# Edge-bias transpose moved to its own PSUM bank and semaphore, with the VectorE steps of each tile reordered

A Trainium2 kernel in raw Bass, reviewed for correctness before it was run.

## The reference

~~~python
import numpy as np
import jax
import jax.numpy as jnp
def _softmax(x, axis=-1):
    return jax.nn.softmax(x, axis=axis)
def _gelu(x):
    return jax.nn.gelu(x, approximate=True)
def _silu(x):
    return jax.nn.silu(x)
def _sigmoid(x):
    return jax.nn.sigmoid(x)
def _layernorm(x, axis=-1, eps=1e-05):
    m = jnp.mean(x, axis=axis, keepdims=True)
    v = jnp.var(x, axis=axis, keepdims=True)
    return (x - m) / jnp.sqrt(v + eps)
def _scatter_add(tgt, idx, src, axis=0):
    return tgt.at[idx].add(src)
def _segment_sum(src, seg, n):
    return jax.ops.segment_sum(src, seg, n)
kernel_name = 'mk_cond_seq_d1_seqx_r2_fe01f2'
def setup_inputs(seed: int=0):
    np.random.seed(seed)
    _w = jnp.asarray
    def _rec_inputs():
        import jax
        import jax.numpy as jnp
        _rk = jax.random.key(seed)
        x = 1.648e-05 + 1 * jax.random.normal(jax.random.fold_in(_rk, 1), (2, 2048, 512), jnp.float32)
        _lenS = 2048 - jax.random.randint(jax.random.fold_in(_rk, 7), (2,), 0, max(1, 2048 // 4) + 1, jnp.int32)
        _lenS2 = 2048 - jax.random.randint(jax.random.fold_in(_rk, 8), (2,), 0, max(1, 2048 // 4) + 1, jnp.int32)
        cond_1024 = 0.00191187 + 0.999416 * jax.random.normal(jax.random.fold_in(_rk, 11), (2, 512), jnp.float32)
        _validS = jnp.arange(2048)[None, :] < _lenS[:, None]
        _validS2 = jnp.arange(2048)[None, :] < _lenS2[:, None]
        _causal = jnp.tril(jnp.ones((2048, 2048), dtype=bool))
        mask_BxSxSx11_ik0 = jnp.where(jnp.ones((2, 2048, 2048, 11), dtype=bool), 0, 1).astype(jnp.int32)
        return (x, cond_1024, mask_BxSxSx11_ik0)
    x, cond_1024, mask_BxSxSx11_ik0 = _rec_inputs()
    def _L0_cond_setup():
        import jax, jax.numpy as jnp
        import numpy as np
        NONGT = 20
        H = 16
        NEG = -9000000000000000.0
        def _gat_attention(self_feat, cond_adj, label_bias, Wq, bq, Wk, bk, Wout, bout):
            B, N, F = self_feat.shape
            ng = min(NONGT, N)
            dh = F // H
            kv = self_feat[:, :ng]
            qh = (self_feat @ Wq.T + bq).reshape(B, N, H, dh)
            kh = (kv @ Wk.T + bk).reshape(B, ng, H, dh)
            aff = jnp.einsum('bnhd,bmhd->bnhm', qh, kh) * (1.0 / np.sqrt(dh))
            mask = cond_adj[:, :, None, :] > 0
            aff = jnp.where(mask, aff, NEG) + label_bias[:, :, None, :]
            w = jax.nn.softmax(aff, axis=-1)
            out_t = jnp.einsum('bnhm,bmf->bnhf', w, kv)
            out = jnp.einsum('bnhf,hgf->bnhg', out_t, Wout) + bout.reshape(H, F // H)
            return out.reshape(B, N, F)
        def _forward(v, q, adj, W_self, b_self, w_bias, b_bias, Wq, bq, Wk, bk, Wout, bout):
            adj_f = adj.astype(jnp.float32)
            exp_v = v
            row_zero = exp_v.sum(-1) == 0
            q_exp = jnp.where(row_zero[..., None], 0.0, q[:, None, :])
            vcq = jnp.concatenate([exp_v, q_exp], axis=-1)
            self_feat = vcq @ W_self.T + b_self
            output = self_feat
            for d in range(2):
                A = adj_f if d == 0 else jnp.swapaxes(adj_f, 1, 2)
                A = A[:, :, :NONGT, :]
                cond = A.sum(-1)
                vb = A @ w_bias + b_bias
                output = output + _gat_attention(self_feat, cond, vb, Wq[d], bq[d], Wk[d], bk[d], Wout[d], bout[d])
            rel = jax.nn.relu(output)
            return exp_v + rel
        key = jax.random.key(seed)
        ks = jax.random.split(key, 8)
        B, N, L, F, Q = (128, 36, 11, 512, 512)
        IN = F + Q
        s = 0.02
        return {'v': jax.random.normal(ks[0], (B, N, F), jnp.float32), 'q': jax.random.normal(ks[1], (B, Q), jnp.float32), 'adj': jax.random.randint(ks[2], (B, N, N, L), 0, 2, jnp.int32), 'W_self': jax.random.normal(ks[3], (F, IN), jnp.float32) * s, 'b_self': jnp.zeros((F,), jnp.float32), 'w_bias': jax.random.normal(ks[4], (L,), jnp.float32) * s, 'b_bias': jnp.zeros((), jnp.float32), 'Wq': jax.random.normal(ks[5], (2, F, F), jnp.float32) * s, 'bq': jnp.zeros((2, F), jnp.float32), 'Wk': jax.random.normal(ks[6], (2, F, F), jnp.float32) * s, 'bk': jnp.zeros((2, F), jnp.float32), 'Wout': jax.random.normal(ks[7], (2, H, F // H, F), jnp.float32) * s, 'bout': jnp.zeros((2, F), jnp.float32)}
    _L0_cond_all = _L0_cond_setup()
    _L0_cond_in = {k: v for k, v in _L0_cond_all.items() if k in ('W_self', 'b_self', 'w_bias', 'b_bias', 'Wq', 'bq', 'Wk', 'bk', 'Wout', 'bout')}
    del _L0_cond_all
    return {'x': x, 'cond_1024': cond_1024, 'mask_BxSxSx11_ik0': mask_BxSxSx11_ik0, 'L0_cond_W_self': _L0_cond_in['W_self'], 'L0_cond_b_self': _L0_cond_in['b_self'], 'L0_cond_w_bias': _L0_cond_in['w_bias'], 'L0_cond_b_bias': _L0_cond_in['b_bias'], 'L0_cond_Wq': _L0_cond_in['Wq'], 'L0_cond_bq': _L0_cond_in['bq'], 'L0_cond_Wk': _L0_cond_in['Wk'], 'L0_cond_bk': _L0_cond_in['bk'], 'L0_cond_Wout': _L0_cond_in['Wout'], 'L0_cond_bout': _L0_cond_in['bout']}
def reference(x, cond_1024, mask_BxSxSx11_ik0, L0_cond_W_self, L0_cond_b_self, L0_cond_w_bias, L0_cond_b_bias, L0_cond_Wq, L0_cond_bq, L0_cond_Wk, L0_cond_bk, L0_cond_Wout, L0_cond_bout):
    import jax
    import jax.numpy as jnp
    def _L0_cond_ref(v, q, adj, W_self, b_self, w_bias, b_bias, Wq, bq, Wk, bk, Wout, bout):
        import jax, jax.numpy as jnp
        import numpy as np
        NONGT = 20
        H = 16
        NEG = -9000000000000000.0
        def _gat_attention(self_feat, cond_adj, label_bias, Wq, bq, Wk, bk, Wout, bout):
            B, N, F = self_feat.shape
            ng = min(NONGT, N)
            dh = F // H
            kv = self_feat[:, :ng]
            qh = (self_feat @ Wq.T + bq).reshape(B, N, H, dh)
            kh = (kv @ Wk.T + bk).reshape(B, ng, H, dh)
            aff = jnp.einsum('bnhd,bmhd->bnhm', qh, kh) * (1.0 / np.sqrt(dh))
            mask = cond_adj[:, :, None, :] > 0
            aff = jnp.where(mask, aff, NEG) + label_bias[:, :, None, :]
            w = jax.nn.softmax(aff, axis=-1)
            out_t = jnp.einsum('bnhm,bmf->bnhf', w, kv)
            out = jnp.einsum('bnhf,hgf->bnhg', out_t, Wout) + bout.reshape(H, F // H)
            return out.reshape(B, N, F)
        def _forward(v, q, adj, W_self, b_self, w_bias, b_bias, Wq, bq, Wk, bk, Wout, bout):
            adj_f = adj.astype(jnp.float32)
            exp_v = v
            row_zero = exp_v.sum(-1) == 0
            q_exp = jnp.where(row_zero[..., None], 0.0, q[:, None, :])
            vcq = jnp.concatenate([exp_v, q_exp], axis=-1)
            self_feat = vcq @ W_self.T + b_self
            output = self_feat
            for d in range(2):
                A = adj_f if d == 0 else jnp.swapaxes(adj_f, 1, 2)
                A = A[:, :, :NONGT, :]
                cond = A.sum(-1)
                vb = A @ w_bias + b_bias
                output = output + _gat_attention(self_feat, cond, vb, Wq[d], bq[d], Wk[d], bk[d], Wout[d], bout[d])
            rel = jax.nn.relu(output)
            return exp_v + rel
        return _forward(v, q, adj, W_self, b_self, w_bias, b_bias, Wq, bq, Wk, bk, Wout, bout)
    x = _L0_cond_ref(x, cond_1024, mask_BxSxSx11_ik0, L0_cond_W_self, L0_cond_b_self, L0_cond_w_bias, L0_cond_b_bias, L0_cond_Wq, L0_cond_bq, L0_cond_Wk, L0_cond_bk, L0_cond_Wout, L0_cond_bout)
    return x
_drawn_inputs = setup_inputs
def setup_inputs(seed=0):
    import zlib
    import numpy as np
    out = dict(_drawn_inputs(seed))
    spreads = {'L0_cond_b_self': (0.0, 0.1),
     'L0_cond_bq': (0.0, 0.1),
     'L0_cond_bk': (0.0, 0.1),
     'L0_cond_bout': (0.0, 0.1)}
    factors = {}
    for name, (base, spread) in spreads.items():
        noise = np.random.default_rng([zlib.crc32(name.encode()), seed]).standard_normal(out[name].shape)
        drawn = base * np.exp(spread * noise) if base else spread * noise
        out[name] = jnp.asarray(drawn.astype(out[name].dtype))
    for name, factor in factors.items():
        out[name] = (out[name] * factor).astype(out[name].dtype)
    return out
~~~

## The kernel before

This version passed the check below.

~~~python
from contextlib import ExitStack
import concourse.bass as bass
from concourse import mybir
F32 = mybir.dt.float32
F32R = mybir.dt.float32r
I32 = mybir.dt.int32
ALU = mybir.AluOpType
ACT = mybir.ActivationFunctionType
AX_X = mybir.AxisListType.X
P = 128
B = 2
F = 512
H = 16
DH = F // H
NG = 20
ND = 2
L = 11
DM = ND * NG
HM = H * DM
HALF = HM // 2
KC = F // P
TPG = 4
HPG = 3
NB = (H + HPG - 1) // HPG
BK = HPG * DM
BF = HPG * DH
Z_ROW = BK
VB_Z = 2 * DM
VB_K = VB_Z + 4
NEG = -9000000000000000.0
HUGE = 3.0e38
SCALE = float(DH) ** -0.5
C_BSELF = 0
C_BQ = C_BSELF + KC
C_BK = C_BQ + ND * KC
C_Q = C_BK + ND * KC
C_WB = C_Q + KC * B
C_BB = C_WB + L
NCOLS = C_BB + 1
def build(nc, x, xT, x20, adj, wselfT, w1, wqT, wkT, woT, cols, bout, out):
    G = x.shape[0]
    GPB = G // B
    N20 = B * NG
    with ExitStack() as ctx:
        def sb(name, shape, dt=F32):
            return ctx.enter_context(nc.sbuf_tensor(name, shape, dt))
        def sem(name):
            return ctx.enter_context(nc.semaphore(name))
        def sems(name, n):
            return [sem(f"{name}{j}") for j in range(n)]
        wself_sb = sb("wself_sb", [P, 2 * KC, F])
        w1_sb = sb("w1_sb", [P, KC, F])
        wq_sb = sb("wq_sb", [P, ND, KC, F])
        wkwo_sb = sb("wkwo_sb", [P, ND, KC, F])
        cols_sb = sb("cols_sb", [P, NCOLS])
        ident = sb("ident", [P, P])
        ones = sb("ones", [P, P])
        x20_sb = sb("x20_sb", [N20, F])
        vcq = sb("vcq", [P, 2 * KC, N20 + B])
        z20 = sb("z20", [P, N20])
        s20T = sb("s20T", [P, KC, N20 + B + 1])
        keyblk = sb("keyblk", [P, ND * KC, B, 4, NG])
        qc = sb("qc", [P, ND * KC, B + 1])
        ws_hi = sb("ws_hi", [P, KC, F], F32R)
        ws_lo = sb("ws_lo", [P, KC, F], F32R)
        g_hi = sb("g_hi", [P, B, KC, HM], F32R)
        g_lo = sb("g_lo", [P, B, KC, HM], F32R)
        rep = sb("rep", [P, B, HM], F32R)
        rep_f = sb("rep_f", [P, HM])
        vblk = sb("vblk", [P, B, F])
        bout_sb = sb("bout_sb", [B + 1, ND, F])
        m_sb = sb("m_sb", [P, ND * KC, F])
        gc_hi = wq_sb[0:B + 1, 0, :, :].rearrange("p a b -> p (a b)")[:, 0:B * HM]\
            .rearrange("p (b n) -> p b n", b=B)
        gc_lo = wq_sb[0:B + 1, 1, :, :].rearrange("p a b -> p (a b)")[:, 0:B * HM]\
            .rearrange("p (b n) -> p b n", b=B)
        v_sb = w1_sb[0:N20, 0:ND, :]
        crow = w1_sb[0:B + 1, ND, :]
        m_flat = m_sb[:, :, :].rearrange("p a b -> p (a b)")
        logit = m_flat[:, 0:HM]
        expd = m_flat[:, HM:2 * HM]
        wT = m_flat[:, 2 * HM:2 * HM + NB * P]
        outb = m_flat[:, 2 * HM + NB * P:2 * HM + NB * P + 2 * F].rearrange("p (s n) -> p s n", s=2)
        xT_sb = sb("xT_sb", [P, TPG, KC, P])
        xh = sb("xh", [P, TPG, KC, P], F32R)
        xl = sb("xl", [P, TPG, KC, P], F32R)
        x_sb = sb("x_sb", [P, TPG, F])
        rowsum = sb("rowsum", [P, TPG])
        rs_junk = sb("rs_junk", [P, F])
        adj_sb = sb("adj_sb", [P, TPG, L, DM], I32)
        vb = sb("vb", [P, TPG, DM])
        cond = sb("cond", [P, TPG, DM])
        negvb = sb("negvb", [P, TPG, DM])
        cap_next = sb("cap_next", [P, TPG, DM])
        cap = sb("cap", [P, TPG, DM])
        vbn = sb("vbn", [P, TPG, P])
        vbT = sb("vbT", [P, 2, P], F32R)
        mx = sb("mx", [P, H * ND])
        den = sb("den", [P, H * ND])
        rden = sb("rden", [P, H * ND])
        w = sb("w", [P, NB, P])
        def ps(name, shape):
            return ctx.enter_context(nc.psum_tensor(name, shape, F32))
        lgP = ps("lgP", [P, 2, 512])
        outP = [ps("outP0", [P, 512]), ps("outP1", [P, 512])]
        trP = ps("trP", [P, 2, 512])
        auxP = [ps("auxP0", [P, 512]), ps("auxP1", [P, 512])]
        foldP = [lgP[:, 0, :], lgP[:, 1, :], outP[0][:, :], outP[1][:, :]]
        x20_in, cols_in, w1_in, bout_in = sem("x20_in"), sem("cols_in"), sem("w1_in"), sem("bout_in")
        wself_in = sems("wself_in", 2)
        wq_in, wk_in, wo_in = sems("wq_in", ND), sem("wk_in"), sem("wo_in")
        consts_ready, keyblk_zeroed, bout_zeroed = sem("consts_ready"), sem("keyblk_zeroed"), sem("bout_zeroed")
        vbn_set, w_set, vblk_zeroed = sem("vbn_set"), sem("w_set"), sem("vblk_zeroed")
        x20T_done, vcqx_ready, sum20_done, z20_ready, vcq_ready = (
            sem("x20T_done"), sem("vcqx_ready"), sem("sum20_done"), sem("z20_ready"), sem("vcq_ready"))
        s20_done, s20_ready = sem("s20_done"), sem("s20_ready")
        m_done, m_ready = sem("m_done"), sem("m_ready")
        k_done, key_ready, qc_done, qc_ready = sem("k_done"), sem("key_ready"), sem("qc_done"), sem("qc_ready")
        fold_done, fold_hi, fold_lo = sem("fold_done"), sem("fold_hi"), sem("fold_lo")
        v_done, v_ready, crow_done, crow_ready = sem("v_done"), sem("v_ready"), sem("crow_done"), sem("crow_ready")
        vblk_in, rep_in, rep_ready, rep_step = sem("vblk_in"), sem("rep_in"), sem("rep_ready"), sem("rep_step")
        ws_hi_ready, ws_lo_ready = sem("ws_hi_ready"), sem("ws_lo_ready")
        vb01_done, vb01_ready, vbT_ready = sem("vb01_done"), sem("vb01_ready"), sem("vbT_ready")
        xT_in, x_in = sems("xT_in", TPG), sems("x_in", TPG)
        adj_in, adj_used = sem("adj_in"), sem("adj_used")
        xh_ready, xl_ready, rowsum_ready, z_ready = sem("xh_ready"), sem("xl_ready"), sem("rowsum_ready"), sem("z_ready")
        vb_step, vb_ready, cap_ready = sem("vb_step"), sem("vb_ready"), sem("cap_ready")
        lg_done, self_done = sem("lg_done"), sems("self_done", TPG)
        masked, max_ready, shifted, exp_ready = sem("masked"), sem("max_ready"), sem("shifted"), sem("exp_ready")
        den_ready, rden_ready, w_ready = sem("den_ready"), sem("rden_ready"), sem("w_ready")
        tr_done, tr_copied = sem("tr_done"), sem("tr_copied")
        pv_done, fin_ready, stored = sem("pv_done"), sem("fin_ready"), sems("stored", 2)
        W_STEPS = 3
        TR_COPIES = 2
        VB_STEPS = L + 4
        def slot_of(i, k):
            return i + k // TPG, k % TPG
        def free(eng, s, n):
            if not (isinstance(n, int) and n <= 0):
                eng.wait_ge(s, n)
        block = ctx.enter_context(nc.Block())
        @block.sync
        def _(sp):
            sp.dma_start(x20_sb[:, :], x20).then_inc(x20_in, 16)
            sp.dma_start(cols_sb[:, :], cols).then_inc(cols_in, 16)
            for half in range(2):
                sp.dma_start(wself_sb[:, half * KC:(half + 1) * KC, :],
                             wselfT[half * F:(half + 1) * F, :].rearrange("(c p) n -> p c n", p=P))\
                    .then_inc(wself_in[half], 16)
            sp.dma_start(w1_sb[:, :, :], w1.rearrange("(c p) n -> p c n", p=P)).then_inc(w1_in, 16)
            for d in range(ND):
                sp.dma_start(wq_sb[:, d, :, :], wqT[d].rearrange("(c p) n -> p c n", p=P)).then_inc(wq_in[d], 16)
            for d in range(ND):
                sp.dma_start(wkwo_sb[:, d, :, :], wkT[d].rearrange("(c p) n -> p c n", p=P)).then_inc(wk_in, 16)
            sp.dma_start(adj_sb[:, :, :, :], adj[0]).then_inc(adj_in, 16)
            for k in range(2):
                sp.dma_start(xT_sb[:, k, :, :], xT[0, k]).then_inc(xT_in[k], 16)
                sp.dma_start(x_sb[:, k, :], x[0, k]).then_inc(x_in[k], 16)
            sp.wait_ge(bout_zeroed, 1)
            sp.dma_start(bout_sb[B:B + 1, :, :], bout).then_inc(bout_in, 16)
            sp.wait_ge(k_done, 1)
            for d in range(ND):
                sp.dma_start(wkwo_sb[:, d, :, :], woT[d].rearrange("(c p) n -> p c n", p=P)).then_inc(wo_in, 16)
            for k in range(2, TPG):
                sp.dma_start(xT_sb[:, k, :, :], xT[0, k]).then_inc(xT_in[k], 16)
                sp.dma_start(x_sb[:, k, :], x[0, k]).then_inc(x_in[k], 16)
            sp.wait_ge(fold_hi, KC * (KC + 1))
            sp.wait_ge(fold_lo, KC * (KC + 1))
            sp.wait_ge(rep_ready, 2)
            for b in range(B):
                for r, src in enumerate((gc_hi[b:b + 1, b, :], gc_lo[b:b + 1, b, :],
                                         gc_hi[B:B + 1, b, :], gc_lo[B:B + 1, b, :])):
                    sp.dma_start(rep[VB_Z + r:VB_Z + r + 1, b, :].bitcast(F32), src).then_inc(rep_in, 16)
            sp.wait_ge(v_ready, ND)
            sp.wait_ge(vblk_zeroed, 1)
            for b in range(B):
                for d in range(ND):
                    for j in range(HPG):
                        r = slice(j * DM + d * NG, j * DM + (d + 1) * NG)
                        sp.dma_start(vblk[r, b, :].rearrange("p (h n) -> p h n", n=DH)[:, j::HPG, :],
                                     v_sb[b * NG:(b + 1) * NG, d, :].rearrange("p (h n) -> p h n", n=DH)[:, j::HPG, :])\
                            .then_inc(vblk_in, 16)
            sp.wait_ge(crow_ready, 2)
            for b in range(B):
                sp.dma_start(vblk[Z_ROW:Z_ROW + 1, b, :], crow[b:b + 1, :]).then_inc(vblk_in, 16)
                sp.dma_start(vblk[Z_ROW + 1:Z_ROW + 2, b, :], crow[B:B + 1, :]).then_inc(vblk_in, 16)
            def turn(i, last):
                if not last:
                    sp.wait_ge(adj_used, i + 1)
                    sp.dma_start(adj_sb[:, :, :, :], adj[i + 1]).then_inc(adj_in, 16)
                for k in range(TPG):
                    if not last:
                        sp.wait_ge(xl_ready, TPG * i + k + 1)
                        sp.dma_start(xT_sb[:, k, :, :], xT[i + 1, k]).then_inc(xT_in[k], 16)
                    sp.wait_ge(fin_ready, TPG * i + k + 1)
                    sp.dma_start(out[i, k], outb[:, k % 2, :]).then_inc(stored[k % 2], 16)
                    if not last:
                        sp.dma_start(x_sb[:, k, :], x[i + 1, k]).then_inc(x_in[k], 16)
            turn(0, False)
            with sp.Fori(1, G - 1) as i:
                turn(i, False)
            turn(G - 1, True)
            for s in range(2):
                sp.wait_ge(stored[s], 16 * G * TPG // 2)
        @block.tensor
        def _(pe):
            def mm(o, a, b, start, stop):
                return nc.tensor.matmul(o, a, b, start=start, stop=stop, skip_group_check=True)
            pe.wait_ge(x20_in, 16)
            pe.wait_ge(consts_ready, 3)
            for c in range(KC):
                last = nc.tensor.transpose(auxP[0][:, c * N20:(c + 1) * N20], x20_sb[:, c * P:(c + 1) * P],
                                           ident[0:N20, 0:N20])
            last.then_inc(x20T_done, 1)
            pe.wait_ge(vcqx_ready, 2)
            for c in range(KC):
                last = mm(auxP[1][:, 0:N20], ones[:, :], vcq[:, c, 0:N20], c == 0, c == KC - 1)
            last.then_inc(sum20_done, 1)
            pe.wait_ge(vcq_ready, 2)
            pe.wait_ge(wself_in[0], 16)
            pe.wait_ge(wself_in[1], 16)
            for f in range(KC):
                for c in range(2 * KC):
                    last = mm(trP[:, 0, f * 64:f * 64 + N20 + B], wself_sb[:, c, f * P:(f + 1) * P],
                              vcq[:, c, :], c == 0, c == 2 * KC - 1)
            last.then_inc(s20_done, 1)
            pe.wait_ge(w1_in, 16)
            for d in range(ND):
                pe.wait_ge(wq_in[d], 16)
                for c in range(KC):
                    n = d * KC + c
                    if n >= 4:
                        pe.wait_ge(m_ready, n - 3)
                    for f in range(KC):
                        last = mm(foldP[n % 4], wq_sb[:, d, f, c * P:(c + 1) * P], w1_sb[:, f, :], f == 0, f == KC - 1)
                    last.then_inc(m_done, 1)
            pe.wait_ge(s20_ready, 3)
            pe.wait_ge(wk_in, 16 * ND)
            for d in range(ND):
                for c in range(KC):
                    n = d * KC + c
                    for f in range(KC):
                        last = mm(trP[:, 1, n * N20:(n + 1) * N20], wkwo_sb[:, d, f, c * P:(c + 1) * P],
                                  s20T[:, f, 0:N20], f == 0, f == KC - 1)
            last.then_inc(k_done, 1)
            for d in range(ND):
                for c in range(KC):
                    n = d * KC + c
                    for f in range(KC):
                        last = mm(auxP[0][:, n * 4:n * 4 + B + 1], wq_sb[:, d, f, c * P:(c + 1) * P],
                                  s20T[:, f, N20:N20 + B + 1], f == 0, f == KC - 1)
            last.then_inc(qc_done, 1)
            for f in range(KC):
                last = nc.tensor.transpose(auxP[1][0:B + 1, f * P:(f + 1) * P], s20T[:, f, N20:N20 + B + 1], ident[:, :])
            last.then_inc(crow_done, 1)
            pe.wait_ge(m_ready, ND * KC)
            pe.wait_ge(key_ready, 4)
            pe.wait_ge(qc_ready, 2)
            n = 0
            for c in range(KC):
                for ic in range(KC + 1):
                    if n >= 4:
                        pe.wait_ge(fold_hi, n - 3)
                        pe.wait_ge(fold_lo, n - 3)
                    for d in range(ND):
                        if ic < KC:
                            o, a = foldP[n % 4], m_sb[:, d * KC + c, ic * P:(ic + 1) * P]
                        else:
                            o, a = foldP[n % 4][0:B + 1], qc[:, d * KC + c, :]
                        o = o[:, 0:B * 4 * DM].rearrange("p (b h n) -> p b h n", b=B, h=4)[:, :, :, d * NG:(d + 1) * NG]
                        last = mm(o, a, keyblk[:, d * KC + c, :, :, :], d == 0, d == 1)
                    last.then_inc(fold_done, 1)
                    n += 1
            pe.wait_ge(wo_in, 16 * ND)
            pe.wait_ge(crow_ready, 2)
            for d in range(ND):
                for f in range(KC):
                    last = mm(auxP[d][0:N20, :], s20T[:, f, 0:N20], wkwo_sb[:, d, f, :], f == 0, f == KC - 1)
                last.then_inc(v_done, 1)
            pe.wait_ge(vb_ready, 1)
            pe.wait_ge(z_ready, 2)
            for k in range(2):
                last = nc.tensor.transpose(trP[:, 1, k * P:(k + 1) * P], vbn[:, k, :], ident[:, :])
            last.then_inc(vb01_done, 1)
            def logits(i, k, b, first=False):
                t = TPG * i + k
                pe.wait_ge(xh_ready, t + 1)
                pe.wait_ge(xl_ready, t + 1)
                free(pe, masked, t)
                if not first:
                    free(pe, vbT_ready, t - 1)
                s = k % TPG
                for c in range(KC):
                    for a, g in ((xh, g_hi), (xh, g_lo), (xl, g_hi)):
                        for h in range(2):
                            mm(lgP[:, h, 0:HALF], a[:, s, c, :], g[:, b, c, h * HALF:(h + 1) * HALF],
                               c == 0 and a is xh and g is g_hi, False)
                for h in range(2):
                    last = mm(lgP[:, h, 0:HALF], vbT[0:VB_K, k % 2, :], rep[0:VB_K, b, h * HALF:(h + 1) * HALF],
                              False, True)
                last.then_inc(lg_done, 1)
            def self_rows(i, k, first=False):
                t = TPG * i + k
                if not first:
                    free(pe, fin_ready, t - 1)
                s = k % TPG
                for c in range(KC):
                    for a, g in ((xh, ws_hi), (xh, ws_lo), (xl, ws_hi)):
                        last = mm(outP[k % 2][:, :], a[:, s, c, :], g[:, c, :],
                                  c == 0 and a is xh and g is ws_hi, False)
                last.then_inc(self_done[s], 1)
            def turned(i, k, ahead, end):
                t = TPG * i + k
                pe.wait_ge(w_ready, W_STEPS * t + W_STEPS)
                free(pe, tr_copied, TR_COPIES * t)
                if not end:
                    free(pe, vbT_ready, t)
                for e in range(NB):
                    last = nc.tensor.transpose(trP[:, e // 4, (e % 4) * P:(e % 4 + 1) * P], w[:, e, :], ident[:, :])
                if ahead:
                    i2, s2 = slot_of(i, k + 2)
                    pe.wait_ge(vb_ready, i2 + 1)
                    pe.wait_ge(z_ready, t + 3)
                    last = nc.tensor.transpose(trP[:, 1, 2 * P:3 * P], vbn[:, s2, :], ident[:, :])
                last.then_inc(tr_done, 1)
            def values(i, k, b):
                t = TPG * i + k
                pe.wait_ge(tr_copied, TR_COPIES * t + TR_COPIES)
                for e in range(NB):
                    n = min(BF, F - e * BF)
                    last = mm(outP[k % 2][:, e * BF:e * BF + n], wT[:, e * P:(e + 1) * P],
                              vblk[:, b, e * BF:e * BF + n], False, e == NB - 1)
                last.then_inc(pv_done, 1)
            pe.wait_ge(ws_hi_ready, 1)
            pe.wait_ge(ws_lo_ready, 1)
            pe.wait_ge(fold_hi, KC * (KC + 1))
            pe.wait_ge(fold_lo, KC * (KC + 1))
            pe.wait_ge(rep_in, 16 * 4 * B)
            pe.wait_ge(vb01_ready, 1)
            logits(0, 0, 0, first=True)
            self_rows(0, 0, first=True)
            pe.wait_ge(vblk_in, 16 * (B * ND * HPG + 2 * B))
            def turn(i, last):
                b = i // GPB
                for k in range(TPG):
                    more = not (last and k == TPG - 1)
                    if more:
                        i1, _ = slot_of(i, k + 1)
                        logits_next = (i, k + 1) if k + 1 < TPG else (i + 1, 0)
                        logits(*logits_next, logits_next[0] // GPB)
                    turned(i, k, not (last and k >= TPG - 2), last and k == TPG - 1)
                    if more:
                        self_rows(*logits_next)
                    values(i, k, b)
            turn(0, False)
            with pe.Fori(1, G - 1) as i:
                turn(i, False)
            turn(G - 1, True)
        @block.scalar
        def _(act):
            def split_hi(i, k):
                i2, s = slot_of(i, k)
                act.wait_ge(xT_in[s], 16 * i2 + 16)
                free(act, self_done[s], i2)
                nc.scalar.activation(xh[:, s, :, :], xT_sb[:, s, :, :], ACT.Copy).then_inc(xh_ready, 1)
                act.wait_ge(x_in[s], 16 * i2 + 16)
                free(act, rowsum_ready, TPG * i + k)
                nc.scalar.activation(rs_junk[:, :], x_sb[:, s, :], ACT.Copy,
                                     accum_out=rowsum[:, s:s + 1]).then_inc(rowsum_ready, 1)
            act.wait_ge(wself_in[0], 16)
            nc.scalar.activation(ws_hi[:, :, :], wself_sb[:, 0:KC, :], ACT.Copy).then_inc(ws_hi_ready, 1)
            for n in range(ND * KC):
                act.wait_ge(m_done, n + 1)
                nc.scalar.activation(m_sb[:, n, :], foldP[n % 4], ACT.Copy).then_inc(m_ready, 1)
            split_hi(0, 0)
            split_hi(0, 1)
            n = 0
            for c in range(KC):
                for ic in range(KC + 1):
                    act.wait_ge(fold_done, n + 1)
                    if ic < KC:
                        o, a = g_hi[:, :, ic, :], foldP[n % 4]
                    else:
                        o, a = gc_hi, foldP[n % 4][0:B + 1]
                    nc.scalar.activation(o[:, :, c * 4 * DM:(c + 1) * 4 * DM].bitcast(F32R),
                                         a[:, 0:B * 4 * DM].rearrange("p (b n) -> p b n", b=B),
                                         ACT.Copy, scale=SCALE).then_inc(fold_hi, 1)
                    n += 1
            for d in range(ND):
                act.wait_ge(v_done, d + 1)
                nc.scalar.activation(v_sb[:, d, :], auxP[d][0:N20, :], ACT.Copy).then_inc(v_ready, 1)
            act.wait_ge(vb01_done, 1)
            nc.scalar.activation(vbT[:, :, :], trP[:, 1, 0:2 * P].rearrange("p (s n) -> p s n", s=2), ACT.Copy)\
                .then_inc(vb01_ready, 1)
            def turn(i, last):
                for k in range(TPG):
                    t = TPG * i + k
                    ahead = not (last and k >= TPG - 2)
                    if ahead:
                        split_hi(i, k + 2)
                    act.wait_ge(shifted, t + 1)
                    free(act, w_ready, W_STEPS * t)
                    nc.scalar.activation(expd, logit, ACT.Exp).then_inc(exp_ready, 1)
                    act.wait_ge(tr_done, t + 1)
                    free(act, pv_done, t)
                    nc.scalar.activation(wT[:, 0:4 * P], trP[:, 0, :], ACT.Copy).then_inc(tr_copied, 1)
                    nc.scalar.activation(wT[:, 4 * P:NB * P], trP[:, 1, 0:2 * P], ACT.Copy).then_inc(tr_copied, 1)
                    if ahead:
                        act.wait_ge(lg_done, t + 1)
                        nc.scalar.activation(vbT[:, k % 2, :], trP[:, 1, 2 * P:3 * P], ACT.Copy)\
                            .then_inc(vbT_ready, 1)
            turn(0, False)
            with act.Fori(1, G - 1) as i:
                turn(i, False)
            turn(G - 1, True)
        @block.vector
        def _(dve):
            nc.vector.memset(vcq[:, 0:KC, N20:N20 + B], 0.0).then_inc(vcqx_ready, 1)
            nc.vector.memset(keyblk[:, :, :, :, :], 0.0).then_inc(keyblk_zeroed, 1)
            dve.wait_ge(x20T_done, 1)
            nc.vector.tensor_copy(vcq[:, 0:KC, 0:N20], auxP[0][:, 0:KC * N20].rearrange("p (c n) -> p c n", c=KC))\
                .then_inc(vcqx_ready, 1)
            dve.wait_ge(sum20_done, 1)
            nc.vector.tensor_scalar(z20[:, :], auxP[1][:, 0:N20], 0.0, None, ALU.not_equal).then_inc(z20_ready, 1)
            dve.wait_ge(cols_in, 16)
            q_cols = cols_sb[:, C_Q:C_Q + KC * B].rearrange("p (c b) -> p c b", b=B)
            dve.wait_ge(z20_ready, 1)
            nc.vector.tensor_tensor(
                vcq[:, KC:2 * KC, 0:N20].rearrange("p c (b m) -> p c b m", b=B),
                z20[:, :].rearrange("p (b m) -> p b m", b=B).unsqueeze(1).to_broadcast([P, KC, B, NG]),
                q_cols.unsqueeze(3).to_broadcast([P, KC, B, NG]), ALU.mult).then_inc(vcq_ready, 1)
            nc.vector.tensor_copy(vcq[:, KC:2 * KC, N20:N20 + B], q_cols).then_inc(vcq_ready, 1)
            dve.wait_ge(ws_hi_ready, 1)
            nc.vector.tensor_tensor(ws_lo[:, :, :], wself_sb[:, 0:KC, :], ws_hi[:, :, :].bitcast(F32), ALU.subtract)\
                .then_inc(ws_lo_ready, 1)
            b_self = cols_sb[:, C_BSELF:C_BSELF + KC]
            dve.wait_ge(s20_done, 1)
            s20P = trP[:, 0, 0:KC * 64].rearrange("p (c n) -> p c n", c=KC)
            nc.vector.tensor_tensor(s20T[:, :, 0:N20], s20P[:, :, 0:N20],
                                    b_self.unsqueeze(2).to_broadcast([P, KC, N20]), ALU.add).then_inc(s20_ready, 1)
            nc.vector.tensor_copy(s20T[:, :, N20:N20 + B], s20P[:, :, N20:N20 + B]).then_inc(s20_ready, 1)
            nc.vector.tensor_copy(s20T[:, :, N20 + B:N20 + B + 1], b_self.unsqueeze(2)).then_inc(s20_ready, 1)
            adj_l = [adj_sb[:, :, j, :] for j in range(L)]
            w_bias = [cols_sb[:, C_WB + j:C_WB + j + 1] for j in range(L)]
            def link(ins, i, step):
                ins.then_inc(vb_step, 1)
                dve.wait_ge(vb_step, VB_STEPS * i + step)
            def edge_bias(i, part):
                if part == 0:
                    dve.wait_ge(adj_in, 16 * i + 16)
                    link(nc.vector.tensor_scalar(vb[:, :, :], adj_l[0], w_bias[0], cols_sb[:, C_BB:C_BB + 1],
                                                 ALU.mult, ALU.add), i, 1)
                for j in (range(1, 6) if part == 0 else range(6, L)):
                    link(nc.vector.scalar_tensor_tensor(vb[:, :, :], adj_l[j], w_bias[j], vb[:, :, :],
                                                        ALU.mult, ALU.add), i, j + 1)
            def edge_rows(i):
                link(nc.vector.tensor_copy(vbn[:, :, 0:DM].bitcast(F32R), vb[:, :, :]), i, L + 1)
                nc.vector.tensor_tensor(vbn[:, :, DM:2 * DM].bitcast(F32R), vb[:, :, :], vbn[:, :, 0:DM],
                                        ALU.subtract).then_inc(vb_ready, 1)
            def edge_cap(i):
                ins = nc.vector.tensor_reduce(cond[:, :, :], adj_sb[:, :, :, :].rearrange("p t l m -> p t m l"),
                                              AX_X, ALU.add)
                link(ins, i, L + 2)
                link(nc.vector.tensor_scalar(cap_next[:, :, :], cond[:, :, :], 0.0, HUGE, ALU.is_gt, ALU.mult), i, L + 3)
                nc.vector.tensor_scalar(negvb[:, :, :], vb[:, :, :], NEG, None, ALU.add).then_inc(adj_used, 1)
            def edge_cap_in(i):
                dve.wait_ge(adj_used, i + 1)
                link(nc.vector.tensor_tensor(negvb[:, :, :], negvb[:, :, :], cap_next[:, :, :], ALU.add), i, L + 4)
                nc.vector.tensor_copy(cap[:, :, :], negvb[:, :, :]).then_inc(cap_ready, 1)
            def row_flags(i, k):
                i2, s = slot_of(i, k)
                dve.wait_ge(rowsum_ready, TPG * i + k + 1)
                nc.vector.tensor_scalar(vbn[:, s, VB_Z:VB_Z + 2], rowsum[:, s:s + 1].to_broadcast([P, 2]),
                                        0.0, None, ALU.not_equal).then_inc(z_ready, 1)
            def shift(i, k):
                t = TPG * i + k
                dve.wait_ge(lg_done, t + 1)
                dve.wait_ge(cap_ready, i + 1)
                nc.vector.tensor_tensor(
                    logit.rearrange("p (a h n) -> p a h n", a=2, n=DM),
                    lgP[:, :, 0:HALF].rearrange("p a (h n) -> p a h n", n=DM),
                    cap[:, k, :].unsqueeze(1).unsqueeze(1).to_broadcast([P, 2, H // 2, DM]),
                    ALU.min).then_inc(masked, 1)
                dve.wait_ge(masked, t + 1)
                soft = logit.rearrange("p (g m) -> p g m", m=NG)
                nc.vector.tensor_reduce(mx[:, :], soft, AX_X, ALU.max).then_inc(max_ready, 1)
                dve.wait_ge(max_ready, t + 1)
                nc.vector.tensor_tensor(soft, soft, mx[:, :].unsqueeze(2).to_broadcast([P, H * ND, NG]),
                                        ALU.subtract).then_inc(shifted, 1)
            def weigh(i, k):
                t = TPG * i + k
                dve.wait_ge(exp_ready, t + 1)
                nc.vector.tensor_reduce(den[:, :], expd.rearrange("p (g m) -> p g m", m=NG), AX_X, ALU.add)\
                    .then_inc(den_ready, 1)
                dve.wait_ge(den_ready, t + 1)
                nc.vector.reciprocal(rden[:, :], den[:, :]).then_inc(rden_ready, 1)
                dve.wait_ge(rden_ready, t + 1)
                free(dve, tr_done, t)
                full = (NB - 1) * BK
                nf = full // NG
                nc.vector.tensor_tensor(
                    w[:, 0:NB - 1, 0:BK].rearrange("p e (g m) -> p e g m", m=NG),
                    expd[:, 0:full].rearrange("p (e g m) -> p e g m", e=NB - 1, m=NG),
                    rden[:, 0:nf].rearrange("p (e g) -> p e g", e=NB - 1).unsqueeze(3)
                    .to_broadcast([P, NB - 1, BK // NG, NG]), ALU.mult).then_inc(w_ready, 1)
                nc.vector.tensor_tensor(
                    w[:, NB - 1, 0:HM - full].rearrange("p (g m) -> p g m", m=NG),
                    expd[:, full:HM].rearrange("p (g m) -> p g m", m=NG),
                    rden[:, nf:].unsqueeze(2).to_broadcast([P, H * ND - nf, NG]), ALU.mult).then_inc(w_ready, 1)
                nc.vector.tensor_scalar(w[:, :, Z_ROW:Z_ROW + 1], rowsum[:, k:k + 1].unsqueeze(1)
                                        .to_broadcast([P, NB, 1]), 0.0, None, ALU.not_equal).then_inc(w_ready, 1)
            def finish(i, k):
                t = TPG * i + k
                dve.wait_ge(pv_done, t + 1)
                dve.wait_ge(x_in[k], 16 * i + 16)
                free(dve, stored[k % 2], 16 * (2 * i + k // 2))
                nc.vector.scalar_tensor_tensor(outb[:, k % 2, :], outP[k % 2][:, :], 0.0, x_sb[:, k, :],
                                               ALU.max, ALU.add).then_inc(fin_ready, 1)
            edge_bias(0, 0)
            edge_bias(0, 1)
            dve.wait_ge(vbn_set, 2)
            edge_rows(0)
            edge_cap(0)
            edge_cap_in(0)
            b_k = cols_sb[:, C_BK:C_BK + ND * KC]
            kP = trP[:, 1, 0:ND * KC * N20].rearrange("p (c b m) -> p c b m", b=B, m=NG)
            dve.wait_ge(k_done, 1)
            dve.wait_ge(keyblk_zeroed, 1)
            for h in range(4):
                r = slice(h * DH, (h + 1) * DH)
                nc.vector.tensor_tensor(keyblk[r, :, :, h, :], kP[r],
                                        b_k[r].unsqueeze(2).unsqueeze(2).to_broadcast([DH, ND * KC, B, NG]),
                                        ALU.add).then_inc(key_ready, 1)
            dve.wait_ge(qc_done, 1)
            qcP = auxP[0][:, 0:ND * KC * 4].rearrange("p (c n) -> p c n", n=4)
            nc.vector.tensor_copy(qc[:, :, 0:B], qcP[:, :, 0:B]).then_inc(qc_ready, 1)
            nc.vector.tensor_tensor(qc[:, :, B:B + 1], qcP[:, :, B:B + 1],
                                    cols_sb[:, C_BQ:C_BQ + ND * KC].unsqueeze(2), ALU.add).then_inc(qc_ready, 1)
            dve.wait_ge(crow_done, 1)
            dve.wait_ge(bout_in, 16)
            nc.vector.tensor_tensor(crow, auxP[1][0:B + 1, :], bout_sb[:, 0, :], ALU.add).then_inc(crow_ready, 1)
            dve.wait_ge(crow_ready, 1)
            nc.vector.tensor_tensor(crow, crow, bout_sb[:, 1, :], ALU.add).then_inc(crow_ready, 1)
            row_flags(0, 0)
            row_flags(0, 1)
            n = 0
            for c in range(KC):
                for ic in range(KC + 1):
                    dve.wait_ge(fold_hi, n + 1)
                    if ic < KC:
                        o, hi, a = g_lo[:, :, ic, :], g_hi[:, :, ic, :], foldP[n % 4]
                    else:
                        o, hi, a = gc_lo, gc_hi, foldP[n % 4][0:B + 1]
                    s = slice(c * 4 * DM, (c + 1) * 4 * DM)
                    nc.vector.scalar_tensor_tensor(o[:, :, s].bitcast(F32R),
                                                   a[:, 0:B * 4 * DM].rearrange("p (b n) -> p b n", b=B),
                                                   SCALE, hi[:, :, s].bitcast(F32), ALU.mult, ALU.subtract)\
                        .then_inc(fold_lo, 1)
                    n += 1
            shift(0, 0)
            dve.wait_ge(w_set, 2)
            weigh(0, 0)
            def turn(i, last):
                for k in range(TPG):
                    more = not (last and k == TPG - 1)
                    if k == TPG - 1 and not last:
                        edge_cap_in(i + 1)
                    if more:
                        shift(*((i, k + 1) if k + 1 < TPG else (i + 1, 0)))
                    if not (last and k >= TPG - 2):
                        row_flags(i, k + 2)
                    finish(i, k)
                    if not last and k == 1:
                        edge_bias(i + 1, 1)
                        edge_rows(i + 1)
                    if more:
                        weigh(*((i, k + 1) if k + 1 < TPG else (i + 1, 0)))
                    if not last and k == 0:
                        edge_bias(i + 1, 0)
                    if not last and k == 2:
                        edge_cap(i + 1)
            turn(0, False)
            with dve.Fori(1, G - 1) as i:
                turn(i, False)
            turn(G - 1, True)
        @block.gpsimd
        def _(pool):
            nc.gpsimd.memset(ident[:, :], 0.0).then_inc(consts_ready, 1)
            nc.gpsimd.memset(ones[:, :], 1.0).then_inc(consts_ready, 1)
            pool.wait_ge(consts_ready, 1)
            nc.gpsimd.affine_select(out=ident[:, :], in_=ident[:, :], compare_op=ALU.not_equal, fill=1.0, base=0,
                                    pattern=[[-1, P]], channel_multiplier=1).then_inc(consts_ready, 1)
            nc.gpsimd.memset(bout_sb[:, :, :], 0.0).then_inc(bout_zeroed, 1)
            nc.gpsimd.memset(vbn[:, :, VB_Z:VB_K], 1.0).then_inc(vbn_set, 1)
            nc.gpsimd.memset(vbn[:, :, VB_K:P], 0.0).then_inc(vbn_set, 1)
            nc.gpsimd.memset(rep_f[:, :], 0.0).then_inc(rep_step, 1)
            for part in range(2):
                pool.wait_ge(rep_step, part + 1)
                nc.gpsimd.affine_select(out=rep_f[:, :], in_=rep_f[:, :], compare_op=ALU.not_equal, fill=1.0,
                                        base=-part * DM, pattern=[[0, H], [-1, DM]], channel_multiplier=1)\
                    .then_inc(rep_step, 1)
            pool.wait_ge(rep_step, 3)
            for b in range(B):
                nc.gpsimd.tensor_copy(rep[:, b, :], rep_f[:, :]).then_inc(rep_ready, 1)
            nc.gpsimd.memset(vblk[:, :, :], 0.0).then_inc(vblk_zeroed, 1)
            nc.gpsimd.memset(w[:, :, :], 0.0).then_inc(w_set, 1)
            pool.wait_ge(w_set, 1)
            nc.gpsimd.memset(w[:, :, Z_ROW + 1:Z_ROW + 2], 1.0).then_inc(w_set, 1)
            def split_lo(i, k):
                i2, s = slot_of(i, k)
                pool.wait_ge(xh_ready, TPG * i + k + 1)
                free(pool, self_done[s], i2)
                nc.gpsimd.tensor_tensor(xl[:, s, :, :], xT_sb[:, s, :, :], xh[:, s, :, :].bitcast(F32),
                                        ALU.subtract).then_inc(xl_ready, 1)
            split_lo(0, 0)
            split_lo(0, 1)
            def turn(i, last):
                for k in range(TPG):
                    if not (last and k >= TPG - 2):
                        split_lo(i, k + 2)
            turn(0, False)
            with pool.Fori(1, G - 1) as i:
                turn(i, False)
            turn(G - 1, True)
        return nc
def kernel(**inputs):
    import numpy as np
    import concourse.bacc as bacc
    from concourse.bass_utils import run_bass_kernel_spmd
    def arr(name):
        return np.asarray(inputs[name])
    x = arr("x")
    adj = arr("mask_BxSxSx11_ik0")
    pre = "L0_cond_"
    n = x.shape[1]
    groups = B * n // (P * TPG)
    x_t = x.reshape(groups, TPG, P, F)
    xT = x_t.reshape(groups, TPG, P, KC, P).transpose(0, 1, 4, 3, 2)
    a0 = adj[:, :, :NG, :].transpose(0, 1, 3, 2)
    a1 = adj[:, :NG, :, :].transpose(0, 2, 3, 1)
    a = np.concatenate([a0, a1], axis=3).reshape(groups, TPG, P, L, DM).transpose(0, 2, 1, 3, 4)
    def columns(v):
        return v.reshape(-1, P).T
    cols = np.concatenate([
        columns(arr(pre + "b_self")), columns(arr(pre + "bq")), columns(arr(pre + "bk")),
        arr("cond_1024").reshape(B, KC, P).transpose(2, 1, 0).reshape(P, KC * B),
        np.broadcast_to(arr(pre + "w_bias"), (P, L)), np.broadcast_to(arr(pre + "b_bias"), (P, 1))], axis=1)
    w_self = arr(pre + "W_self")
    arrays = {
        "x": x_t, "xT": xT, "x20": x[:, :NG].reshape(B * NG, F), "adj": a,
        "wselfT": w_self.T, "w1": w_self[:, :F],
        "wqT": arr(pre + "Wq").transpose(0, 2, 1), "wkT": arr(pre + "Wk").transpose(0, 2, 1),
        "woT": arr(pre + "Wout").reshape(ND, F, F).transpose(0, 2, 1),
        "cols": cols, "bout": arr(pre + "bout").reshape(1, ND, F),
    }
    arrays = {k: np.ascontiguousarray(v) for k, v in arrays.items()}
    nc = bacc.Bacc("TRN2", target_bir_lowering=False, num_devices=1)
    aps = {k: nc.dram_tensor(f"in_{k}", v.shape, mybir.dt.from_np(v.dtype), kind="ExternalInput").ap()
           for k, v in arrays.items()}
    out = nc.dram_tensor("out", x_t.shape, F32, kind="ExternalOutput").ap()
    build(nc, *(aps[k] for k in arrays), out)
    r = run_bass_kernel_spmd(nc, [{f"in_{k}": v for k, v in arrays.items()}], core_ids=[0])
    return r.results[0]["out"].reshape(B, n, F)
~~~

## The change

The transpose of the edge-bias rows for the tile two ahead leaves the softmax-weight transposes. It gets its own TensorE step `turned_vb`, its own bank `auxP[0]` and its own semaphore `vbtr_done`, so `turned` no longer waits for `vbT_ready`, `vb_ready` or `z_ready`. On VectorE, `finish` moves to the end of each tile's turn. The edge work can then run while TensorE is still on the self rows and the value matmuls, and the next tile's `weigh` while it is still on the value matmuls.

~~~diff
--- before.py
+++ after.py
@@ -120,8 +120,9 @@
         v_done, v_ready, crow_done, crow_ready = sem("v_done"), sem("v_ready"), sem("crow_done"), sem("crow_ready")
         vblk_in, rep_in, rep_ready, rep_step = sem("vblk_in"), sem("rep_in"), sem("rep_ready"), sem("rep_step")
         ws_hi_ready, ws_lo_ready = sem("ws_hi_ready"), sem("ws_lo_ready")
         vb01_done, vb01_ready, vbT_ready = sem("vb01_done"), sem("vb01_ready"), sem("vbT_ready")
+        vbtr_done = sem("vbtr_done")
         xT_in, x_in = sems("xT_in", TPG), sems("x_in", TPG)
         adj_in, adj_used = sem("adj_in"), sem("adj_used")
         xh_ready, xl_ready, rowsum_ready, z_ready = sem("xh_ready"), sem("xl_ready"), sem("rowsum_ready"), sem("z_ready")
         vb_step, vb_ready, cap_ready = sem("vb_step"), sem("vb_ready"), sem("cap_ready")
@@ -308,22 +309,22 @@
                     for a, g in ((xh, ws_hi), (xh, ws_lo), (xl, ws_hi)):
                         last = mm(outP[k % 2][:, :], a[:, s, c, :], g[:, c, :],
                                   c == 0 and a is xh and g is ws_hi, False)
                 last.then_inc(self_done[s], 1)
-            def turned(i, k, ahead, end):
+            def turned(i, k):
                 t = TPG * i + k
                 pe.wait_ge(w_ready, W_STEPS * t + W_STEPS)
                 free(pe, tr_copied, TR_COPIES * t)
-                if not end:
-                    free(pe, vbT_ready, t)
                 for e in range(NB):
                     last = nc.tensor.transpose(trP[:, e // 4, (e % 4) * P:(e % 4 + 1) * P], w[:, e, :], ident[:, :])
-                if ahead:
-                    i2, s2 = slot_of(i, k + 2)
-                    pe.wait_ge(vb_ready, i2 + 1)
-                    pe.wait_ge(z_ready, t + 3)
-                    last = nc.tensor.transpose(trP[:, 1, 2 * P:3 * P], vbn[:, s2, :], ident[:, :])
                 last.then_inc(tr_done, 1)
+            def turned_vb(i, k):
+                t = TPG * i + k
+                i2, s2 = slot_of(i, k)
+                free(pe, vbT_ready, t - 2)
+                pe.wait_ge(vb_ready, i2 + 1)
+                pe.wait_ge(z_ready, t + 1)
+                nc.tensor.transpose(auxP[0][:, 0:P], vbn[:, s2, :], ident[:, :]).then_inc(vbtr_done, 1)
             def values(i, k, b):
                 t = TPG * i + k
                 pe.wait_ge(tr_copied, TR_COPIES * t + TR_COPIES)
                 for e in range(NB):
@@ -347,11 +348,13 @@
                     if more:
                         i1, _ = slot_of(i, k + 1)
                         logits_next = (i, k + 1) if k + 1 < TPG else (i + 1, 0)
                         logits(*logits_next, logits_next[0] // GPB)
-                    turned(i, k, not (last and k >= TPG - 2), last and k == TPG - 1)
+                    turned(i, k)
                     if more:
                         self_rows(*logits_next)
+                    if not (last and k >= TPG - 2):
+                        turned_vb(i, k + 2)
                     values(i, k, b)
             turn(0, False)
             with pe.Fori(1, G - 1) as i:
                 turn(i, False)
@@ -405,11 +408,11 @@
                     free(act, pv_done, t)
                     nc.scalar.activation(wT[:, 0:4 * P], trP[:, 0, :], ACT.Copy).then_inc(tr_copied, 1)
                     nc.scalar.activation(wT[:, 4 * P:NB * P], trP[:, 1, 0:2 * P], ACT.Copy).then_inc(tr_copied, 1)
                     if ahead:
+                        act.wait_ge(vbtr_done, t + 1)
                         act.wait_ge(lg_done, t + 1)
-                        nc.scalar.activation(vbT[:, k % 2, :], trP[:, 1, 2 * P:3 * P], ACT.Copy)\
-                            .then_inc(vbT_ready, 1)
+                        nc.scalar.activation(vbT[:, k % 2, :], auxP[0][:, 0:P], ACT.Copy).then_inc(vbT_ready, 1)
             turn(0, False)
             with act.Fori(1, G - 1) as i:
                 turn(i, False)
             turn(G - 1, True)
@@ -565,21 +568,22 @@
                     more = not (last and k == TPG - 1)
                     if k == TPG - 1 and not last:
                         edge_cap_in(i + 1)
                     if more:
-                        shift(*((i, k + 1) if k + 1 < TPG else (i + 1, 0)))
+                        i1, k1 = (i, k + 1) if k + 1 < TPG else (i + 1, 0)
+                        shift(i1, k1)
                     if not (last and k >= TPG - 2):
                         row_flags(i, k + 2)
-                    finish(i, k)
+                    if not last and k == 0:
+                        edge_bias(i + 1, 0)
                     if not last and k == 1:
                         edge_bias(i + 1, 1)
                         edge_rows(i + 1)
-                    if more:
-                        weigh(*((i, k + 1) if k + 1 < TPG else (i + 1, 0)))
-                    if not last and k == 0:
-                        edge_bias(i + 1, 0)
                     if not last and k == 2:
                         edge_cap(i + 1)
+                    if more:
+                        weigh(i1, k1)
+                    finish(i, k)
             turn(0, False)
             with dve.Fori(1, G - 1) as i:
                 turn(i, False)
             turn(G - 1, True)
~~~

## The check

The check is the build for the chip, then a run in the instruction-level simulator with its race detector on. The run must end, and the outputs must be finite and agree with the reference within bounds. The ways it can end:

A. it passes
B. a data race: two accesses to the same memory (SBUF, PSUM or DRAM) that nothing orders, a PSUM bank conflict among them
C. a semaphore race: a wait that different increments can meet, or an increment or clear that is not ordered with a wait and can change what the wait sees
D. deadlock or hang: instructions wait on each other for ever, whether the build finds the cycle, the simulator stops, or the run times out
E. NaN or inf turns up in an output or on the way
F. wrong values: finite, but they differ from the reference by more than the check allows
G. a read of memory that was never written or still holds another tile's data, or an access out of bounds
H. the build refuses the kernel: no space, an operand or instruction that the hardware rules do not allow, or a check of the builder such as low-precision accumulation
I. the chip stops the program with an error

## The review, before the run

Notation: t = 4i + k is the turn, and G = 8 groups of four tiles.

**`auxP[0]`, new use.** Its last setup reader is the ScalarE copy into `v_sb`. That copy increments `v_ready`, SP waits for it before the `vblk` loads, and TensorE waits for all of `vblk_in` before `turn(0)`. In the loop, `turned_vb` waits `free(pe, vbT_ready, t - 2)`, so the previous copy out is complete, and ScalarE waits `vbtr_done, t + 1`. No other engine uses the bank. Safe.

**`vbT`.** ScalarE overwrites slot k%2 after `lg_done, t + 1`. Logits of tile t+1 wait for `vbT_ready` ≥ t, which covers tile t+1's copy. Safe.

**`trP`.** `turned` waits `tr_copied` ≥ 2t, and both ScalarE copies count. The third block of bank 1 is no longer used. Safe.

**Counts.** `vbtr_done` and `vbT_ready` each rise once per turn, except in the last two turns. Both sides skip those under the same condition. `z_ready` starts at 2 and rises to t+3 in turn t; `turned_vb(i, k + 2)` asks for t+3. Safe.

**Deadlock.** `weigh(t+1)` needs exp(t+1), which follows ScalarE's turn t, including its wait on `vbtr_done`. That transpose follows `self_rows(t+1)`, which needs `fin_ready` ≥ t, meaning `finish(t-1)`, the last VectorE step of turn t-1. `split_hi(t+3)` needs the x load issued after that same `finish(t-1)`. The edge work at k = 0 needs `adj[i+1]`, which SP issues after `finish(4i-1)`. No cycle.

**`outP`, `outb`, `w`, `rowsum`.** `self_rows(t+2)` waits for `finish(t)`. `weigh(t+1)` waits `tr_done` ≥ t+1. ScalarE rewrites a `rowsum` slot two turns after its tile's turn, behind `w_ready`. Safe.

**`vbn`: the place that deserves least trust.** VectorE writes it in `row_flags` and `edge_rows`; TensorE reads it in `turned_vb`. There is one copy with four tile slots, and `edge_rows(i + 1)` writes columns 0:80 of all four slots at k = 1. Slot 3 of group i is transposed in that same turn, t = 4i+1, by `turned_vb(i, 3)`.

Before the change, VectorE ran `finish(i, 1)` before `edge_rows(i + 1)`. `finish` waits `dve.wait_ge(pv_done, t + 1)`. `values(i, 1)` followed the transpose of slot 3 in TensorE order, so that wait also protected `vbn`.

Now `finish(i, k)` comes after `edge_rows` and `weigh`. In turn 4i+1, VectorE's last wait tied to TensorE before `edge_rows` is in `shift`: `lg_done` ≥ 4i+3, the logits of tile 4i+2. TensorE's order is logits(4i+2), `turned(4i+1)`, `self_rows(4i+2)`, then `turned_vb(i, 3)`. The read comes three steps after the last event VectorE has seen. `edge_bias(i + 1, 1)` and `edge_rows` wait only on VectorE's own `vb_step`.

Nothing on the reading side closes the gap. `pe.wait_ge(vb_ready, i2 + 1)` asks for i+1, which was reached a group earlier, and it sets no upper limit. `z_ready` comes from `row_flags(i, 3)`, which VectorE runs just before the edge work.

Slots 0 to 2 are covered: logits(4i+2) waited for `vbT_ready` ≥ 4i+1, so tiles up to 4i+2 are already transposed. Slot 3 is not.

With i = 0, at turn 1, `edge_rows(1)` can overwrite `vbn[:, 3, 0:80]` while or before TensorE transposes tile 3. Tile 3 would then get group 1's edge bias. The same conflict recurs in every group but the last. The Trainium skill, "Trainium Architecture — The Big Picture", says the engines run in parallel and synchronize only through semaphores, so issue order across the two engines protects nothing here. Wrong values could follow, but the race detector should report the unordered write and read first.

**Shapes and uninitialised reads.** The transpose fills [128, 128] of `auxP[0]`, and every `vbn` column has been written. No new allocation, one more semaphore, numerics unchanged.

Chances: A 5%, B 88%, C 1%, D 2%, E 0%, F 3%, G 0%, H 1%, I 0%.
Forecast: B

## The result

The version failed with a data race.

~~~text
RaceCondition: Single-core race (core 0)
WRITE(vbn) without proper synchronization with prior op READ(vbn) which is PE instruction #324, but this WRITE is only synchronized with PE instructions through #305.
Prior Instruction I-619 :  PE Matmult wait:S[z_ready]>=4 out=[dt.float32@auxP0_set:[[512, 128], [1, 128]]] in=[dt.float32@ident_set:[[128, 128], [1, 128]], dt.float32@vbn_set+384:[[512, 128], [1, 128]]] start_tensor_calc=True stop_tensor_calc=True is_transpose=True tile_size=(128, 128) tile_position=(0, 0)  update:S[vbtr_done]++1
Current Instruction I-1914 : DVE TensorCopy wait:S[vb_step]>=26 out=[dt.float32r@vbn_set:[[512, 128], [128, 4], [1, 40]]] in=[dt.float32@vb_set:[[160, 128], [1, 160]]]  update:S[vb_step]++1
~~~

## The repair

A later version passed the same check. Against the failing version:

~~~diff
--- before.py
+++ after.py
@@ -577,8 +577,9 @@
                         edge_bias(i + 1, 0)
                     if not last and k == 1:
                         edge_bias(i + 1, 1)
+                    if not last and k == 2:
+                        dve.wait_ge(vbtr_done, TPG * i + 2)
                         edge_rows(i + 1)
-                    if not last and k == 2:
                         edge_cap(i + 1)
                     if more:
                         weigh(i1, k1)
~~~

## Why

**The fault.** `vbn` exists once, with four tile slots. The first instruction of `edge_rows` is `nc.vector.tensor_copy(vbn[:, :, 0:DM].bitcast(F32R), vb[:, :, :])`. It writes columns 0:40 of all four slots for the next group. Slot 3 of the present group must have been transposed by then, and nothing in the changed code ensures it.

**Which instructions raced.** `VB_STEPS` is 15, so `vb_step >= 26` is 15·1 + 11. That is the last link of `edge_bias(1, 1)`, so the write is `edge_rows(1)`, which the first turn (group 0) runs at k = 1. On the reading side, `z_ready >= 4` is t + 1 with t = 3, and the offset 384 is 3·128. The read is therefore `turned_vb(0, 3)`, which TensorE also runs at k = 1.

**What VectorE knew.** Before `edge_rows(1)`, its last wait on a TensorE event is in `shift(0, 2)`: `dve.wait_ge(lg_done, t + 1)`, that is `lg_done` ≥ 3, the logits of tile 2. After those logits TensorE issues six transposes in `turned(0, 1)`, twelve matmuls in `self_rows(0, 2)`, and then the transpose of slot 3. That is 19 instructions on, and 324 − 305 = 19, which agrees with the two numbers in the message. The waits inside `edge_bias(1, 1)` and `edge_rows(1)` are on `vb_step`, VectorE's own semaphore. `pe.wait_ge(vb_ready, i2 + 1)` makes the read wait for the old data and sets no limit on newer data.

**Which part of the change did it.** The VectorE reorder did. In the passing version `finish(i, 1)` ran before `edge_rows(i + 1)`. Its `dve.wait_ge(pv_done, t + 1)` waits for value matmuls that follow the slot-3 transpose in TensorE order, so a wait meant for `outP` also protected `vbn`. The change moves `finish` to the end of the turn. Moving the transpose into `turned_vb` did not create the hole. The old place in `turned` also follows the logits of tile 2, and `turned_vb` still precedes `values`. This split is read from the code; neither half of the change was run alone.

**The repair.** It moves `edge_rows(i + 1)` from k = 1 to k = 2 and puts `dve.wait_ge(vbtr_done, TPG * i + 2)` before it. `vbtr_done` rises once per turn until the last two, and tile 4i+3 is transposed in turn 4i+1, so its increment brings the count to exactly 4i+2. This is a cure: it orders the write after the completed read.

Either half should suffice. With the move alone, `finish(i, 1)` and `shift(i, 3)` precede `edge_rows`, and both wait for TensorE work later than the transpose. With the wait alone at k = 1, VectorE could stall there. It should not deadlock, because from VectorE that transpose needs only `finish(i, 0)`, `weigh(i, 1)`, `row_flags(i, 3)` and earlier work. Neither half alone was run. Merging the two `k == 2` blocks only keeps `edge_rows` ahead of `edge_cap`, as the step numbers of `vb_step` require. The next reader, the transpose of slot 0 of group i+1, still waits for `vb_ready` ≥ i+2.

**Not settled.** The message proves missing order. It does not show that the write ever overtook the read. The value comparison would not have shown it either. `mask_BxSxSx11_ik0` is zero everywhere and `b_bias` is zero, so `vb` is zero in every group and the overwrite stores the same values.

## On a chip

It could do harm: the Trainium skill's "Trainium Architecture — The Big Picture" says engines run in parallel and synchronize only through semaphores, so VectorE could replace slot 3 before TensorE reads it, and that tile would get the next group's edge bias. With the inputs of this check the bytes would be equal, so the damage would need a mask that differs between groups (`b_bias` is one scalar, the same for every group); no chip run is shown.

## The review in hindsight

The forecast was right, and so was the place: slot 3 of `vbn`, `edge_rows` against `turned_vb(i, 3)`. The deciding step was to ask what had ordered the two before the change. It found that `dve.wait_ge(pv_done, t + 1)` in `finish` "also protected `vbn`", and then looked for VectorE's last wait on TensorE in the new order, `lg_done` ≥ 4i+3. The message confirms this: the read lies 19 TensorE instructions past that point.

One step went unchecked: "Wrong values could follow". The setup code makes the mask all zeros and leaves `b_bias` at zero, so every group's edge bias is the same. For this check the value comparison could not have shown the overwrite; the race detector did object.

## What to carry to other kernels

When a step that contains a wait is moved later, list every buffer that the steps now ahead of it write, and find for each the wait that orders the write after its last reader. A wait placed for one buffer may have been protecting another. On the reader's side, a wait that says the data is ready does not stop the writer from going on to the next round; a single-copy buffer that one engine reads and another engine rewrites needs a wait back from the reader, direct or through later work that is itself ordered after the read, here the count on `vbtr_done`.
